# A change to a kernel

A Trainium2 kernel in raw Bass. Each change is traced through the code before it is run; then its result is given, and at the end why.

## The inputs

From the reference program:

~~~python
kernel_name = 'mk_perceiver_d1_seqx_r4_7b1e54'
~~~

The reference program's inputs, by name, type and shape:

~~~text
x: float32 [32, 32, 256]
ctx_1024: float32 [32, 257, 256]
mask_1x1xSxS2_ik1: int32 [1, 1, 32, 257]
L0_xattn_Wq: float32 [256, 256]
L0_xattn_bq: float32 [256]
L0_xattn_Wk: float32 [256, 256]
L0_xattn_bk: float32 [256]
L0_xattn_Wv: float32 [256, 256]
L0_xattn_bv: float32 [256]
L0_xattn_Wo: float32 [256, 256]
L0_xattn_bo: float32 [256]
L0_attn_W_Q: float32 [256, 256]
L0_attn_W_K: float32 [256, 256]
L0_attn_W_V: float32 [256, 256]
L0_attn_W_O: float32 [256, 256]
L0_ffn_router_w: float32 [256, 8]
L0_ffn_w0_kernel: float32 [8, 256, 1368]
L0_ffn_w1_kernel: float32 [8, 256, 1368]
L0_ffn_wo_kernel: float32 [8, 1368, 256]
~~~

## The kernel

This version passes the check below. Parts that the changes do not touch are left out, as marked.

~~~python
from contextlib import ExitStack
import concourse.bass as bass
from concourse import mybir
F32 = mybir.dt.float32
F32R = mybir.dt.float32r
I32 = mybir.dt.int32
ALU = mybir.AluOpType
ACT = mybir.ActivationFunctionType
X = mybir.AxisListType.X
P = 128
B, S, D = 32, 32, 256
SC = 257
NH, DH = 16, 16
KH = D // P
BT = P // S
TT = B // BT
HG = P // S
G = NH // HG
E, CAP = 8, 32
HF = 1368
HT = -(-HF // P)
SL = TT * CAP
WF = 3
SP_ = SL // P
EPS = 1e-5
RW, RH = 4, 3
EQ = 4
NT = EQ * HT
MASKED = -1e20
NC_ = 128 + 128 + 16 + 8 + 8 + 32 + 4 + 8 + 8 + 256
def constants():
# ... lines 32 to 34 left out
    before = (p[:, None] < p[None, :])
# ... lines 36 to 46 left out
    return table
def build(nc, x, ctx_in, mask, weights, xbq, xbk, xbv, xbo, router, w0, w1, wo, table, out):
    with ExitStack() as stack:
        program(nc, stack, x, ctx_in, mask, weights, xbq, xbk, xbv, xbo, router, w0, w1, wo, table, out)
def program(nc, stack, x, ctx_in, mask, weights, xbq, xbk, xbv, xbo, router, w0, w1, wo, table, out):
    def sb(name, shape, dt=F32, scope=stack):
        return scope.enter_context(nc.sbuf_tensor(name, shape, dt))
    def f(ap):
        return ap.bitcast(F32)
    tab = sb("tab", [P, NC_])
    at = [0]
    def column(n):
        at[0] += n
        return tab[:, at[0] - n:at[0]]
    ident, before = column(P), column(P)
# ... lines 62 to 65 left out
    WT_hi = sb("WT_hi", [P, 8, KH, D], F32R)
    WT_lo = sb("WT_lo", [P, 8, KH, D], F32R)
    x_sb = sb("x_sb", [P, TT, D])
# ... lines 69 to 71 left out
    VL_all = sb("VL_all", [P, TT, D], scope=crossed)
# ... lines 73 to 76 left out
    bo_row = sb("bo_row", [P, D])
    router_sb = sb("router_sb", [P, KH, E])
    C_all = sb("C_all", [P, TT, E * CAP])
# ... lines 80 to 82 left out
    mask_i = sb("mask_i", [P, SC], I32, early)
    mask_add = sb("mask_add", [P, SC], scope=early)
    QT = sb("QT", [P, KH, TT * P], scope=early)
    KLT = sb("KLT", [P, KH, B], scope=early)
    ctx_raw = sb("ctx_raw", [P, 4, KH, D], scope=early)
    prep = ExitStack()
    bias_raw = sb("bias_raw", [3 * KH, P], scope=prep)
    xn = sb("xn", [P, TT, D], scope=prep)
    bn = sb("bn", [P, TT, 6], scope=prep)
    mv = sb("mv", [P, TT, 2], scope=prep)
    rstd = sb("rstd", [P, TT], scope=prep)
    xnT_hi = sb("xnT_hi", [P, KH, TT * P], F32R, prep)
    xnT_lo = sb("xnT_lo", [P, KH, TT * P], F32R, prep)
    last_raw = sb("last_raw", [B, D], scope=prep)
    lastT_hi = sb("lastT_hi", [P, KH, B, S], F32R, prep)
    lastT_lo = sb("lastT_lo", [P, KH, B, S], F32R, prep)
    w_raw = sb("w_raw", [P, 8, KH, D], scope=prep)
    prep.close()
    ctxT_hi = sb("ctxT_hi", [P, 2, KH, 2 * P], F32R, early)
    ctxT_lo = sb("ctxT_lo", [P, 2, KH, 2 * P], F32R, early)
    KT = sb("KT", [P, 2, KH, SC + 1], scope=early)
    V = sb("V", [P, 4, 2, D], scope=early)
    Qb = sb("Qb", [P, 2, KH, HG, S], scope=early)
    Sc = sb("Sc", [P, 2, G, SC + 1], scope=early)
    Pr = sb("Pr", [P, 2, G, SC + 1], scope=early)
    nmax = sb("nmax", [P, 2, G], scope=early)
    PT = sb("PT", [P, 2, 2, G, P], scope=early)
    rinv = sb("rinv", [P, NH], scope=early)
    Ot = sb("Ot", [P, D], scope=early)
    OT_hi, OT_lo = sb("OT_hi", [P, KH, P], F32R, early), sb("OT_lo", [P, KH, P], F32R, early)
    ln_bn = {w: sb("ln_bn" + w, [P, 6], scope=early) for w in "bc"}
    ln_mv = {w: sb("ln_mv" + w, [P, 2], scope=early) for w in "bc"}
    ln_r = {w: sb("ln_r" + w, [P, 1], scope=early) for w in "bc"}
    y1, y2 = sb("y1", [P, D], scope=early), sb("y2", [P, D], scope=early)
    yT_hi, yT_lo = sb("yT_hi", [P, KH, P], F32R, early), sb("yT_lo", [P, KH, P], F32R, early)
    qk_s = sb("qk_s", [P, 2 * NH, DH], scope=early)
    qk = sb("qk", [P, 2 * D], scope=early)
    Vs = sb("Vs", [P, 2, NH, DH + 1], scope=early)
    kT = sb("kT", [P, KH, P], scope=early)
    qTb = sb("qTb", [P, KH, BT, HG, S], scope=early)
    sc2 = sb("sc2", [P, 2, 2, BT, S], scope=early)
    pr2 = sb("pr2", [P, 2, 2, BT, S], scope=early)
    mx2, inv2 = (sb(n, [P, NH], scope=early) for n in ("mx2", "inv2"))
    PTd = sb("PTd", [P, G, HG, BT, S], scope=early)
    O2 = sb("O2", [P, D], scope=early)
    O2T_hi, O2T_lo = sb("O2T_hi", [P, KH, P], F32R, early), sb("O2T_lo", [P, KH, P], F32R, early)
# ... lines 129 to 144 left out
    CT = sb("CT", [P, TT, 2, P])
    act = sb("act", [P, RH, SL])
    W2_hi, W2_lo = sb("W2_hi", [P, RW, D], F32R), sb("W2_lo", [P, RW, D], F32R)
    hid = sb("hid", [P, RH, SL])
    hid_hi, hid_lo = sb("hid_hi", [P, RW, SL], F32R), sb("hid_lo", [P, RW, SL], F32R)
    Y = sb("Y", [P, TT, 2, D])
    fin = sb("fin", [P, 4, D])
    bank = stack.enter_context(nc.psum_tensor("bank", [P, 8, 512], F32))
    bk = [bank[:, i, :] for i in range(8)]
    names = """const_in x_in bias_in bo_in last_in w_made w_hi w_lo router_in mask_in xbo_done
        ones_set maskb_set ln1_stats ln1_var ln1_rstd ln1_done
        first_made first_act first_dve
        ctx_turned ctx_hi ctx_lo k_made v_made k_ready kl_ready v_ready qb_ready s_made s_read
        p_ready sums_ready pt_made pt0_ready pt1_ready o_made o_read stats_moved
        a_inv a_last a_add a_norm a_oT_made a_oT_hi a_oT_lo a_wo_made a_x1
        b_bn b_mv b_var b_r b_y b_yT_made b_yT_hi b_yT_lo b_qk_made b_v_made b_cos b_sin b_rope b_v
        b_qkT_made b_kT b_qT b_s0_made b_s_made b_scaled b_max b_shift b_exp b_inv b_pT_made b_pT_act b_pT_dve b_o_made b_o
        b_oT_made b_oT_hi b_oT_lo b_wo_made b_x2
        c_bn c_mv c_var c_r c_y c_yT_made c_yT c_logits_made c_lg c_rounded c_kept r_dve r_shifted r_exp r_chosen r_pos_made r_slots r_first r_both r_disp
        r_x_made r_x_kept diag_zero
        split_act split_dve split_pool h_made gelu_done h_done hhi_done hlo_done y_made
        y_read_act y_read_dve ct_made ct_read comb_made fin_done out_done hi2 turns_ve turns_po""".split()
    sm = {n: stack.enter_context(nc.semaphore(n)) for n in names}
    w_in = [stack.enter_context(nc.semaphore(f"w_in{i}")) for i in range(8)]
    ctx_in_sem = [stack.enter_context(nc.semaphore(f"ctx_in{i}")) for i in range(4)]
    CH = [(0, 4), (4, 8), (8, HT)]
    raw_in = [stack.enter_context(nc.semaphore(f"raw_in{i}")) for i in range(len(CH))]
    def width(t):
        return min(P, HF - t * P)
    def product3(pe, dst, a_hi, a_lo, b_hi, b_lo, first, last):
        pe.matmul(dst, a_hi, b_lo, start=first, stop=False)
        pe.matmul(dst, a_lo, b_hi, start=False, stop=False)
        return pe.matmul(dst, a_hi, b_hi, start=False, stop=last)
    slots = [("bias", 0)] + [("w", i) for i in range(WF)] + [("lastT", 0), ("kl", 0)] + [("vl", c) for c in range(4)]
    slots += [("xT", c) for c in range(4)] + [("q", c) for c in range(4)]
    by_dve = [k in ("w", "xT", "lastT") for k, _ in slots]
    def free_slot(eng, n):
        if n >= 8:
            eng.wait_ge(sm["first_act"], n - 7)
            if any(by_dve[:n - 7]):
                eng.wait_ge(sm["first_dve"], sum(by_dve[:n - 7]))
    NS = len(slots)
    RAW_DMAS = [3, 3, 4]
    def split_ready(eng, e, t):
        for c, (t0, t1) in enumerate(CH):
            if t == t0:
                eng.wait_ge(raw_in[c], 16 * RAW_DMAS[c] * (e + 1))
    def exists(n, count):
        return not isinstance(n, int) or 0 <= n < count
    def beyond(n, least):
        return not isinstance(n, int) or n >= least
    def one(n):
        return slice(n, n + 1) if isinstance(n, int) else bass.ds(n, 1)
    def tile_of(array, t):
        return array[:, one(t), :].rearrange("p a n -> p (a n)")
    def halves(ap):
        return ap.rearrange("p (k n) -> p k n", k=KH)
    def front(t):
        return bk[1] if isinstance(t, int) and t == TT - 1 else bk[2]
    def back(t):
        return bk[5] if isinstance(t, int) and t == TT - 1 else bk[6]
    def values_of(t):
        return Vs[:, int(isinstance(t, int) and t == TT - 1)]
    BATCHES = [(0, TT - 2), (TT - 2, TT)]
    def late_weights(j, u):
        return {0: (3, 4), 1: (5, 6), 2: (7,)}.get(u, ()) if isinstance(j, int) and j == 0 else ()
    def pipeline(step):
        def run(eng):
            for j in range(3):
                step(j)
            with eng.Fori(3, TT - 1) as j:
                step(j)
            step(TT - 1)
        return run
    def wait_freed(eng, name, half_, n, ring):
        eng.wait_ge(sm[name], NT * half_ + max(n - ring + 1, 0) + 1)
    def done(half_, n):
        return NT * half_ + n + 2
    block_ = stack.enter_context(nc.Block())
    @block_.sync
    def _(sp):
        def load_weight(i):
            sp.dma_start(w_raw[:, i, :, :], weights[i].rearrange("(o p) n -> p o n", p=P)).then_inc(w_in[i], 16)
        sp.dma_start(tab[:, :], table).then_inc(sm["const_in"], 16)
        for i in range(WF):
            load_weight(i)
        sp.dma_start(last_raw[:, :], ctx_in[:, SC - 1, :]).then_inc(sm["last_in"], 16)
        for i, vec in enumerate((xbq, xbk, xbv)):
            sp.dma_start(bias_raw[KH * i:KH * i + KH, :], vec.rearrange("(k p) -> k p", p=P)).then_inc(sm["bias_in"], 16)
        sp.dma_start(x_sb[:, :, :], x.rearrange("(j b) s d -> (b s) j d", b=BT)).then_inc(sm["x_in"], 16)
        sp.dma_start(bo_row[:, :], xbo.rearrange("(a n) -> a n", a=1).broadcast_to([P, D])).then_inc(sm["bo_in"], 16)
        for h in range(HG):
            sp.dma_start(mask_i[h * S:(h + 1) * S, :], mask[0, 0]).then_inc(sm["mask_in"], 16)
        def load_ctx(j, first):
            for u in range(4):
                b = 4 * j + u
                if not first:
                    sp.wait_ge(sm["ctx_turned"], b - 3)
                src = ctx_in[bass.ds(b, 1), 0:2 * P, :] if not isinstance(b, int) else ctx_in[b:b + 1, 0:2 * P, :]
                sp.dma_start(ctx_raw[:, u, :, :], src.rearrange("a (t p) d -> p (a t) d", p=P)).then_inc(ctx_in_sem[u], 16)
        load_ctx(0, True)
        for i in range(WF, 8):
            load_weight(i)
        sp.dma_start(router_sb[:, :, :], router.rearrange("(k p) e -> p k e", p=P)).then_inc(sm["router_in"], 16)
        with sp.Fori(1, TT) as j:
            load_ctx(j, False)
        def load_expert(e, first):
            for c, (t0, t1) in enumerate(CH):
                if not first:
                    for s in ("split_act", "split_dve", "split_pool"):
                        sp.wait_ge(sm[s], HT * (e - 1) + t1 + 1)
                a, z = t0 * P, min(t1 * P, HF)
                for n, w in enumerate((w0, w1)):
                    src = w[bass.ds(e, 1), :, a:z] if not first else w[e:e + 1, :, a:z]
                    sp.dma_start(raw01[:, n, :, a:z], src.rearrange("a (k p) n -> p (a k) n", p=P)).then_inc(raw_in[c], 16)
                full = z // P * P
                src = wo[bass.ds(e, 1), a:full, :] if not first else wo[e:e + 1, a:full, :]
                sp.dma_start(raw2[:, t0:full // P, :], src.rearrange("a (t p) n -> p (a t) n", p=P)).then_inc(raw_in[c], 16)
                if full < z:
                    src = wo[bass.ds(e, 1), full:z, :] if not first else wo[e:e + 1, full:z, :]
                    sp.dma_start(raw2[0:z - full, HT - 1, :], src.rearrange("a p n -> p (a n)")).then_inc(raw_in[c], 16)
        sp.wait_ge(sm["o_read"], B)
        sp.wait_ge(sm["stats_moved"], B)
        load_expert(0, True)
        with sp.Fori(1, E) as e:
            load_expert(e, False)
        sp.wait_ge(raw_in[0], 16 * RAW_DMAS[0] * E)
        sp.sem_inc(raw_in[0], 16 * RAW_DMAS[0])
        out_v = out.rearrange("(j b) s d -> (b s) j d", b=BT)
        for j in range(TT):
            sp.wait_ge(sm["fin_done"], j + 1)
            sp.dma_start(out_v[:, j, :], fin[:, j % 4, :]).then_inc(sm["out_done"], 16)
        sp.wait_ge(sm["out_done"], 16 * TT)
    @block_.tensor
    def _(pe):
        pe.wait_ge(sm["const_in"], 16)
        for n, (kind, i) in enumerate(slots):
            dst = bk[n % 8]
            free_slot(pe, n)
            if kind == "bias":
                pe.wait_ge(sm["bias_in"], 48)
                last = pe.transpose(dst[:, 0:3 * KH], bias_raw[:, :], ident[0:3 * KH, 0:3 * KH])
            elif kind == "w":
# ... lines 288 to 298 left out
            elif kind == "q":
                t, n0 = i // 2, i % 2 * 512
                if i == 0:
                    pe.wait_ge(sm["first_act"], n)
                    pe.wait_ge(sm["first_dve"], sum(by_dve[:n]))
                for k in range(KH):
                    last = product3(pe, dst, WT_hi[:, 0, k, t * P:(t + 1) * P], WT_lo[:, 0, k, t * P:(t + 1) * P],
                                    xnT_hi[:, k, n0:n0 + 512], xnT_lo[:, k, n0:n0 + 512], k == 0, k == KH - 1)
            elif kind == "lastT":
                pe.wait_ge(sm["last_in"], 16)
                for k in range(KH):
                    last = pe.transpose(dst[:, k * B:(k + 1) * B], last_raw[:, k * P:(k + 1) * P], ident[0:B, 0:B])
            elif kind == "kl":
                pe.wait_ge(sm["first_act"], n)
                pe.wait_ge(sm["first_dve"], sum(by_dve[:n]))
                for t in range(KH):
                    for k in range(KH):
                        last = product3(pe, dst[:, t * B:(t + 1) * B], WT_hi[:, 1, k, t * P:(t + 1) * P],
                                        WT_lo[:, 1, k, t * P:(t + 1) * P], lastT_hi[:, k, :, 0], lastT_lo[:, k, :, 0],
                                        k == 0, k == KH - 1)
            elif kind == "vl":
                for h in range(2):
                    b = (2 * i + h) * BT
                    for k in range(KH):
                        hi, lo = lastT_hi[:, k, b:b + BT, :], lastT_lo[:, k, b:b + BT, :]
                        last = product3(pe, dst[:, h * D:(h + 1) * D], hi, lo, WT_hi[:, 2, k, :], WT_lo[:, 2, k, :],
                                        k == 0, k == KH - 1)
            last.then_inc(sm["first_made"], 1)
        pe.wait_ge(sm["first_act"], NS)
        pe.wait_ge(sm["first_dve"], sum(by_dve))
        def turn_ctx(b, r, landed):
            if not exists(b, B):
                return
            pe.wait_ge(ctx_in_sem[r], landed)
            if beyond(b, 4):
                pe.wait_ge(sm["pt1_ready"], b - 3)
# ... lines 335 to 411 left out
        def turn_weight(i):
            pe.wait_ge(w_in[i], 16)
            if i >= WF + 2:
                pe.wait_ge(sm["w_lo"], i - WF - 1)
            for k in range(KH):
                for o in range(KH):
                    last = pe.transpose(bk[(2, 6)[(i - WF) % 2]][:, k * D + o * P:k * D + (o + 1) * P],
                                        w_raw[:, i, o, k * P:(k + 1) * P], ident)
            last.then_inc(sm["w_made"], 1)
        def turn_cross(t):
            if not exists(t, TT):
                return
            pe.wait_ge(sm["a_norm"], t + 1)
            if isinstance(t, int) and t == 0:
                pe.wait_ge(sm["w_lo"], 8 - WF)
            if beyond(t, 1) and front(t) is bk[2]:
                pe.wait_ge(sm["b_scaled"], t)
            for k in range(KH):
                last = pe.transpose(front(t)[:, k * P:(k + 1) * P], Ot[:, k * P:(k + 1) * P], ident)
            last.then_inc(sm["a_oT_made"], 1)
        def project_cross(t):
            if not exists(t, TT):
                return
            pe.wait_ge(sm["a_oT_hi"], t + 1)
            pe.wait_ge(sm["a_oT_lo"], t + 1)
            for k in range(KH):
                last = product3(pe, front(t)[:, 0:D], OT_hi[:, k, :], OT_lo[:, k, :], WT_hi[:, 3, k, :], WT_lo[:, 3, k, :],
                                k == 0, k == KH - 1)
            last.then_inc(sm["a_wo_made"], 1)
        def turn_norm(t):
            if not exists(t, TT):
                return
            pe.wait_ge(sm["b_y"], t + 1)
            for k in range(KH):
                last = pe.transpose(front(t)[:, k * P:(k + 1) * P], y1[:, k * P:(k + 1) * P], ident)
            last.then_inc(sm["b_yT_made"], 1)
# ... lines 448 to 461 left out
        def turn_qk(t):
            if not exists(t, TT):
                return
            pe.wait_ge(sm["b_rope"], t + 1)
            pe.wait_ge(sm["b_v"], t + 1)
            for i in range(4):
                last = pe.transpose(front(t)[:, i * P:(i + 1) * P], qk[:, i * P:(i + 1) * P], ident)
            last.then_inc(sm["b_qkT_made"], 1)
# ... lines 470 to 483 left out
        def turn_self_probs(t):
            if not exists(t, TT):
                return
            pe.wait_ge(sm["b_exp"], t + 1)
            for g in range(G):
                last = pe.transpose(back(t)[:, g * P:(g + 1) * P], pr2[:, g % 2, g // 2, :, :], ident)
            last.then_inc(sm["b_pT_made"], 1)
# ... lines 491 to 501 left out
        def turn_self(t):
            if not exists(t, TT):
                return
            pe.wait_ge(sm["b_o"], t + 1)
            for k in range(KH):
                last = pe.transpose(back(t)[:, k * P:(k + 1) * P], O2[:, k * P:(k + 1) * P], ident)
            last.then_inc(sm["b_oT_made"], 1)
        def project_out(t):
            if not exists(t, TT):
                return
            pe.wait_ge(sm["b_oT_hi"], t + 1)
            pe.wait_ge(sm["b_oT_lo"], t + 1)
            for k in range(KH):
                last = product3(pe, back(t)[:, 0:D], O2T_hi[:, k, :], O2T_lo[:, k, :], WT_hi[:, 7, k, :], WT_lo[:, 7, k, :],
                                k == 0, k == KH - 1)
            last.then_inc(sm["b_wo_made"], 1)
        def turn_router(t):
            if not exists(t, TT):
                return
            pe.wait_ge(sm["c_y"], t + 1)
            for k in range(KH):
                last = pe.transpose(back(t)[:, k * P:(k + 1) * P], y2[:, k * P:(k + 1) * P], ident)
            last.then_inc(sm["c_yT_made"], 1)
        def logits(t):
            if not exists(t, TT):
                return
            pe.wait_ge(sm["c_yT"], t + 1)
            for k in range(KH):
                last = pe.matmul(back(t)[:, 0:E], yTf[:, k, :], router_sb[:, k, :], start=k == 0, stop=k == KH - 1)
            last.then_inc(sm["c_logits_made"], 1)
# ... lines 532 to 586 left out
        def positions(k):
            t0, t1 = BATCHES[k]
            n = (t1 - t0) * E
            pe.wait_ge(sm["r_chosen"], k + 1)
            pe.matmul(bk[0][:, 0:2 * n], before, chosen[:, :, t0:t1, :], start=True, stop=True)
            pe.matmul(bk[0][:, 2 * n:3 * n], ones[:, :], chosen[:, 0, t0:t1, :], start=True, stop=True)\
              .then_inc(sm["r_pos_made"], 1)
        def dispatch(t):
            pe.wait_ge(sm["c_kept"], t + 1)
            pe.wait_ge(sm["r_disp"], t + 1)
            if t >= 1:
                pe.wait_ge(sm["r_x_kept"], t)
            for i, src in enumerate((y_hi, y_lo)):
                for m in range(KH):
                    last = pe.matmul(bk[3 + i][:, m * D:(m + 1) * D], src[:, t, m * P:(m + 1) * P], disp[:, t % 2, :],
                                     start=True, stop=True)
            last.then_inc(sm["r_x_made"], 1)
        def turn_weights_of(i):
            if i >= 1:
                pe.wait_ge(sm["ct_read"], i)
            for q in range(4):
                t, k = 2 * i + q // 2, q % 2
                last = pe.transpose(bk[7][:, q * P:(q + 1) * P], C_all[:, t, k * P:(k + 1) * P], ident)
            last.then_inc(sm["ct_made"], 1)
# ... lines 611 to 708 left out
    def _(ac):
        for n, (kind, i) in enumerate(slots):
            src = bk[n % 8]
            ac.wait_ge(sm["first_made"], n + 1)
            if kind == "bias":
                last = ac.activation(bias_col[:, :], src[:, 0:3 * KH], ACT.Copy)
            elif kind == "w":
                last = ac.activation(WT_hi[:, i, :, :], src.rearrange("p (k n) -> p k n", k=KH), ACT.Copy)
            elif kind == "xT":
                last = ac.activation(xnT_hi[:, :, i * D:(i + 1) * D], src.rearrange("p (k n) -> p k n", k=KH), ACT.Copy)
            elif kind == "q":
                t, n0 = i // 2, i % 2 * 512
                last = ac.activation(QT[:, t, n0:n0 + 512], src, ACT.Identity, bias=bq_col[:, t:t + 1])
            elif kind == "lastT":
                last = ac.activation(lastT_hi[:, :, :, :].rearrange("p k b s -> p (k b) s"),
                                     src[:, 0:KH * B].unsqueeze(2).broadcast_to([P, KH * B, S]), ACT.Copy)
            elif kind == "kl":
                for t in range(KH):
                    last = ac.activation(KLT[:, t, :], src[:, t * B:(t + 1) * B], ACT.Identity, bias=bk_col[:, t:t + 1])
            elif kind == "vl":
                last = ac.activation(VL_all[:, 2 * i:2 * i + 2, :], src.rearrange("p (k n) -> p k n", k=2), ACT.Copy)
            last.then_inc(sm["first_act"], 1)
        def split_weight(i):
            ac.wait_ge(sm["w_made"], i - WF + 1)
            ac.activation(WT_hi[:, i, :, :], halves(bk[(2, 6)[(i - WF) % 2]]), ACT.Copy).then_inc(sm["w_hi"], 1)
        def split_ctx(b, r):
            if not exists(b, B):
                return
            ac.wait_ge(sm["ctx_turned"], b + 1)
            if beyond(b, 2):
                ac.wait_ge(sm["v_made"], b - 1)
            ac.activation(ctxT_hi[:, r % 2, :, :], halves(bk[0]), ACT.Copy).then_inc(sm["ctx_hi"], 1)
        def keep_keys(b, r):
            if not exists(b, B):
                return
            ac.wait_ge(sm["k_made"], b + 1)
            if beyond(b, 2):
                ac.wait_ge(sm["s_made"], 2 * b - 2)
            for t in range(KH):
                last = ac.activation(KT[:, r % 2, t, 0:2 * P], bk[1][:, t * D:(t + 1) * D], ACT.Identity,
                                     bias=bk_col[:, t:t + 1])
            last.then_inc(sm["k_ready"], 1)
        def keep_values(b, r):
            if not exists(b, B):
                return
            ac.wait_ge(sm["v_made"], b + 1)
            if beyond(b, 4):
                ac.wait_ge(sm["o_made"], b - 3)
            ac.activation(V[:, r % 4, :, :], bk[7].rearrange("p (t n) -> p t n", t=2), ACT.Copy)\
              .then_inc(sm["v_ready"], 1)
        def exps(b, r, gs):
            if not exists(b, B):
                return
            for g in gs:
                ac.wait_ge(sm["s_read"], 4 * b + g + 1)
                if g == 0 and beyond(b, 2):
                    ac.wait_ge(sm["pt_made"], 2 * b - 2)
                    ac.wait_ge(sm["stats_moved"], b - 1)
                ac.activation(Pr[:, r % 2, g, 0:SC], Sc[:, r % 2, g, 0:SC], ACT.Exp, bias=nmax[:, r % 2, g:g + 1],
                              scale=-1.0, accum_out=Pr[:, r % 2, g, SC:SC + 1]).then_inc(sm["p_ready"], 1)
        def keep_probs(b, r):
            if not exists(b, B):
                return
            ac.wait_ge(sm["pt_made"], 2 * b + 1)
            if beyond(b, 2):
                ac.wait_ge(sm["o_made"], b - 1)
            ac.activation(PT[:, r % 2, 0, :, :], bk[5].rearrange("p (g n) -> p g n", g=G), ACT.Copy)\
              .then_inc(sm["pt0_ready"], 1)
        def keep(t, made, dst, src, ready):
            if not exists(t, TT):
                return
            ac.wait_ge(sm[made], t + 1)
            if made == "b_v_made" and beyond(t, 1) and front(t) is bk[2]:
                ac.wait_ge(sm["b_o_made"], t)
            ac.activation(dst, src, ACT.Copy).then_inc(sm[ready], 1)
        def split_cross(t):
            if not exists(t, TT):
                return
            ac.wait_ge(sm["a_oT_made"], t + 1)
            for k in range(KH):
                last = ac.activation(OT_hi[:, k, :], front(t)[:, k * P:(k + 1) * P], ACT.Identity, bias=bv_col[:, k:k + 1])
            last.then_inc(sm["a_oT_hi"], 1)
        def keep_self_values(t):
            keep(t, "b_v_made", values_of(t)[:, :, 0:DH], front(t)[:, 0:D].rearrange("p (h d) -> p h d", d=DH), "b_v")
        def split_norm(t):
            keep(t, "b_yT_made", yT_hi[:, :, :], halves(front(t)[:, 0:D]), "b_yT_hi")
        def keep_self_keys(t):
            keep(t, "b_qkT_made", kT[:, :, :], halves(front(t)[:, D:2 * D]), "b_kT")
        def split_self(t):
            keep(t, "b_oT_made", O2T_hi[:, :, :], halves(back(t)[:, 0:D]), "b_oT_hi")
        def keep_router(t):
            keep(t, "c_yT_made", yTf[:, :, :], halves(back(t)[:, 0:D]), "c_yT")
        def keep_logits(t):
            if exists(t, TT):
                keep(t, "c_logits_made", tile_of(lg, t), back(t)[:, 0:E], "c_lg")
        def self_exp(t):
            if not exists(t, TT):
                return
            ac.wait_ge(sm["b_shift"], t + 1)
            if beyond(t, 1):
                ac.wait_ge(sm["b_pT_made"], t)
            ac.activation(pr2[:, :, :, :, :], sc2[:, :, :, :, :], ACT.Exp).then_inc(sm["b_exp"], 1)
# ... lines 811 to 855 left out
        def split(half_, n):
            if n >= NT:
                return
            e, t = EQ * half_ + n // HT, n % HT
            w = width(t)
            split_ready(ac, e, t)
            wait_freed(ac, "h_made", half_, n, RW)
            ac.activation(W01_hi[:, n % RW, :, :, 0:w].rearrange("p i k n -> p (i k) n"),
                          raw01[:, :, :, t * P:t * P + w].rearrange("p i k n -> p (i k) n"), ACT.Copy)\
              .then_inc(sm["split_act"], 1)
        def keep_expert(half_, q):
            ac.wait_ge(sm["y_made"], done(half_, HT * q + HT - 1))
            for g in range(2):
                dst = Y[q * CAP:(q + 1) * CAP, g::4, one(half_), :].rearrange("p h a n -> p (h a) n")
                last = ac.activation(dst, halves(bk[6 + q % 2][g * CAP:(g + 1) * CAP, :]), ACT.Copy)
            last.then_inc(sm["y_read_act"], 1)
# ... lines 872 to 875 left out
        def router_exp(k):
            t0, t1 = BATCHES[k]
            ac.wait_ge(sm["r_shifted"], k + 1)
            ac.activation(eq_[:, t0:t1, :], rest[:, t0:t1, :], ACT.Exp).then_inc(sm["r_exp"], 1)
        def keep_inputs(t):
            ac.wait_ge(sm["r_x_made"], t + 1)
            for i, dst in enumerate((XT_hi, XT_lo)):
                last = ac.activation(dst[:, :, :, t * CAP:(t + 1) * CAP],
                                     bk[3 + i].rearrange("p (k e c) -> p k e c", k=KH, e=E), ACT.Copy)
            last.then_inc(sm["r_x_kept"], 1)
        def keep_weights_of(i):
            ac.wait_ge(sm["ct_made"], i + 1)
            ac.activation(CT[:, 2 * i:2 * i + 2, :, :], bk[7].rearrange("p (t k n) -> p t k n", t=2, k=2), ACT.Copy)\
              .then_inc(sm["ct_read"], 1)
# ... lines 890 to 925 left out
        with ac.Fori(0, E // EQ) as half_:
            for n in range(NT):
# ... lines 928 to 933 left out
                wait_freed(ac, "y_made", half_, n, RW)
                ac.activation(hid_hi[0:w, n % RW, :], hid[0:w, n % RH, :], ACT.Copy).then_inc(sm["hhi_done"], 1)
                if n % HT == 2 and n > HT:
                    keep_expert(half_, n // HT - 1)
# ... lines 938 to 942 left out
    def _(ve):
        ve.memset(ones[:, :], 1.0)
        ve.memset(half[:, :], -0.5).then_inc(sm["ones_set"], 1)
        def low(n, kind, i):
            ve.wait_ge(sm["first_act"], n + 1)
            src = bk[n % 8]
            if kind == "w":
                hi, lo = WT_hi[:, i, :, :], WT_lo[:, i, :, :]
            elif kind == "xT":
                hi, lo = xnT_hi[:, :, i * D:(i + 1) * D], xnT_lo[:, :, i * D:(i + 1) * D]
            if kind == "lastT":
                hi, lo = (z[:, :, :, :].rearrange("p k b s -> p (k b) s") for z in (lastT_hi, lastT_lo))
                src = src[:, 0:KH * B].unsqueeze(2).broadcast_to([P, KH * B, S])
            else:
                src = halves(src)
            ve.tensor_tensor(lo, src, f(hi), ALU.subtract).then_inc(sm["first_dve"], 1)
        for n, (kind, i) in enumerate(slots):
            if kind in ("w", "lastT"):
                low(n, kind, i)
        ve.wait_ge(sm["x_in"], 16)
        for j in range(TT):
            ve.bn_stats(bn[:, j, :], x_sb[:, j, :]).then_inc(sm["ln1_stats"], 1)
        ve.wait_ge(sm["ln1_stats"], TT)
        for j in range(TT):
            ve.bn_aggr(mv[:, j, :], bn[:, j, :]).then_inc(sm["ln1_stats"], 1)
        ve.wait_ge(sm["ln1_stats"], 2 * TT)
        ve.tensor_scalar(mv[:, :, 1], mv[:, :, 1], EPS, None, ALU.add).then_inc(sm["ln1_var"], 1)
        ve.wait_ge(sm["ln1_rstd"], 1)
        for j in range(TT):
            ve.tensor_scalar(xn[:, j, :], x_sb[:, j, :], mv[:, j, 0:1], rstd[:, j:j + 1], ALU.subtract, ALU.mult)\
              .then_inc(sm["ln1_done"], 1)
        for n, (kind, i) in enumerate(slots):
            if kind == "xT":
                low(n, kind, i)
        ve.wait_ge(sm["mask_in"], 64)
        ve.tensor_scalar(mask_add[:, :], mask_i[:, :], 0.0, MASKED * 4.0, ALU.is_equal, ALU.mult).then_inc(sm["maskb_set"], 1)
        def split_weight(i):
            ve.wait_ge(sm["w_hi"], i - WF + 1)
            ve.tensor_tensor(WT_lo[:, i, :, :], halves(bk[(2, 6)[(i - WF) % 2]]), f(WT_hi[:, i, :, :]), ALU.subtract)\
              .then_inc(sm["w_lo"], 1)
        def split_ctx(b, r):
            if not exists(b, B):
                return
            ve.wait_ge(sm["ctx_hi"], b + 1)
            if beyond(b, 2):
                ve.wait_ge(sm["v_made"], b - 1)
            ve.tensor_tensor(ctxT_lo[:, r % 2, :, :], halves(bk[0]), f(ctxT_hi[:, r % 2, :, :]), ALU.subtract)\
              .then_inc(sm["ctx_lo"], 1)
# ... lines 991 to 1001 left out
        def rows_of(array, b, r):
            t = b // BT if isinstance(b, int) else (b - r) // BT
            return array[r * S:(r + 1) * S, one(t)]
        def keep_outputs(b, r):
            if not exists(b, B):
                return
            ve.wait_ge(sm["o_made"], b + 1)
            rows = rows_of(O_all, b, r).rearrange("p a n -> p (a n)").rearrange("p (g h d) -> p g h d", g=G, h=HG)
            for h in range(HG):
                src = bk[7][h * S:(h + 1) * S, 0:D].rearrange("p (g h d) -> p g h d", g=G, h=HG)[:, :, h, :]
                last = ve.tensor_copy(rows[:, :, h, :], src)
            last.then_inc(sm["o_read"], 1)
        def move_stats(b, r):
            ve.wait_ge(sm["p_ready"], 4 * b + 4)
            rows = rows_of(stat_all, b, r).rearrange("p a h k -> p (a h) k").rearrange("p (g h) k -> p g h k", h=HG)
            for h in range(HG):
                last = ve.tensor_copy(rows[:, :, h, :], Pr[h * S:(h + 1) * S, r % 2, :, SC - 1:SC + 1])
            last.then_inc(sm["stats_moved"], 1)
        def keep_probs(b, r, part):
            if not exists(b, B):
                return
            if part == 0:
                move_stats(b, r)
                return
            ve.wait_ge(sm["pt_made"], 2 * b + 2)
            if beyond(b, 2):
                ve.wait_ge(sm["o_made"], b - 1)
            ve.tensor_copy(PT[:, r % 2, 1, :, :], bk[0].rearrange("p (g n) -> p g n", g=G)).then_inc(sm["pt1_ready"], 1)
        def invert_sums(t):
            if not exists(t, TT):
                return
            ve.wait_ge(sm["stats_moved"], BT * t + BT)
            if beyond(t, 1):
                ve.wait_ge(sm["a_norm"], t)
            ve.sem_inc(sm["turns_ve"], 1)
            ve.reciprocal(rinv[:, :], stat_all[:, one(t), :, 1].rearrange("p a h -> p (a h)")).then_inc(sm["a_inv"], 1)
        def split_cross(t):
            if not exists(t, TT):
                return
            ve.wait_ge(sm["a_oT_hi"], t + 1)
            for k in range(KH):
                last = ve.scalar_tensor_tensor(out=OT_lo[:, k, :], in0=front(t)[:, k * P:(k + 1) * P], scalar=bv_col[:, k:k + 1],
                                               in1=f(OT_hi[:, k, :]), op0=ALU.add, op1=ALU.subtract)
            last.then_inc(sm["a_oT_lo"], 1)
        def add_and_norm(t, who, part):
# ... lines 1047 to 1057 left out
            added = ("a_x1", "b_x2")[who == "c"]
            ve.tensor_tensor(tile_of(x_sb, t), src[:, 0:D], tile_of(x_sb, t), ALU.add).then_inc(sm[added], 1)
            ve.wait_ge(sm[added], t + 1)
            if beyond(t, 1):
                ve.wait_ge(sm[who + "_y"], t)
            ve.sem_inc(sm["turns_ve"], 1)
            ve.bn_stats(ln_bn[who][:, :], tile_of(x_sb, t)).then_inc(sm[who + "_bn"], 1)
            ve.wait_ge(sm[who + "_bn"], t + 1)
            ve.sem_inc(sm["turns_ve"], 1)
            ve.bn_aggr(ln_mv[who][:, :], ln_bn[who][:, :]).then_inc(sm[who + "_mv"], 1)
            ve.wait_ge(sm[who + "_mv"], t + 1)
            ve.tensor_scalar(ln_mv[who][:, 1:2], ln_mv[who][:, 1:2], EPS, None, ALU.add).then_inc(sm[who + "_var"], 1)
        def low_parts(t, hi_done, lo, src, hi, ready):
            if not exists(t, TT):
                return
            ve.wait_ge(sm[hi_done], t + 1)
            ve.tensor_tensor(lo, src, f(hi), ALU.subtract).then_inc(sm[ready], 1)
        def split_norm(t):
            low_parts(t, "b_yT_hi", yT_lo[:, :, :], halves(front(t)[:, 0:D]), yT_hi[:, :, :], "b_yT_lo")
        def split_self(t):
            low_parts(t, "b_oT_hi", O2T_lo[:, :, :], halves(back(t)[:, 0:D]), O2T_hi[:, :, :], "b_oT_lo")
        def rotate(t):
# ... lines 1080 to 1085 left out
            turned = qk[:, :].rearrange("p (h d) -> p h d", d=DH)
            ve.tensor_tensor(turned, pq, cos16.unsqueeze(1).broadcast_to([P, 2 * NH, DH]), ALU.mult).then_inc(sm["b_cos"], 1)
            ve.tensor_tensor(qk_s[:, :, 0::2], pq[:, :, 1::2], nsin8.unsqueeze(1).broadcast_to([P, 2 * NH, DH // 2]),
                             ALU.mult)
# ... lines 1090 to 1116 left out
        def normalise(t):
            if not exists(t, TT):
                return
            ve.wait_ge(sm["b_o_made"], t + 1)
            sums = back(t)[:, 0:NH * (DH + 1)].rearrange("p (h d) -> p h d", d=DH + 1)
            ve.reciprocal(inv2[:, :], sums[:, :, DH]).then_inc(sm["b_inv"], 1)
            ve.wait_ge(sm["b_inv"], t + 1)
            ve.tensor_tensor(O2[:, :].rearrange("p (h d) -> p h d", d=DH), sums[:, :, 0:DH],
                             inv2[:, :].unsqueeze(2).broadcast_to([P, NH, DH]), ALU.mult).then_inc(sm["b_o"], 1)
        def spread_probs(t):
            if not exists(t, TT):
# ... lines 1128 to 1175 left out
        def chain(ins):
            ins.then_inc(sm["r_dve"], 1)
            count[0] += 1
            ve.wait_ge(sm["r_dve"], count[0])
        def batch(k):
            t = slice(*BATCHES[k])
            n = t.stop - t.start
            return t, n, (lambda a: a[:, t].unsqueeze(2).broadcast_to([P, n, E])), \
                (lambda a: a.unsqueeze(1).broadcast_to([P, n, E]))
        def shift_logits(k):
            t, n, per_expert, _ = batch(k)
            ve.wait_ge(sm["c_lg"], t.stop)
            chain(ve.tensor_reduce(rmax[:, t], lg[:, t, :], X, ALU.max))
            ve.tensor_tensor(rest[:, t, :], lg[:, t, :], per_expert(rmax), ALU.subtract).then_inc(sm["r_shifted"], 1)
        def gates_of(k):
            t, n, per_expert, _ = batch(k)
            ve.wait_ge(sm["r_exp"], k + 1)
            chain(ve.tensor_reduce(rsum[:, t], eq_[:, t, :], X, ALU.add))
            chain(ve.reciprocal(rinv_[:, t], rsum[:, t]))
            chain(ve.tensor_tensor(gates[:, t, :], eq_[:, t, :], per_expert(rinv_), ALU.mult))
# ... lines 1196 to 1221 left out
        def weigh(t):
            ve.tensor_scalar(C_all[:, t, :], slot_no, slot_of[:, 0, t:t + 1], gate[:, 0, t:t + 1], ALU.is_equal, ALU.mult)
            if t >= 2:
                ve.wait_ge(sm["r_both"], t - 1)
            ve.tensor_scalar(second[:, t % 2, :], slot_no, slot_of[:, 1, t:t + 1], gate[:, 1, t:t + 1],
                             ALU.is_equal, ALU.mult).then_inc(sm["r_first"], 1)
        def tokens_of(t):
            ve.wait_ge(sm["r_both"], t + 1)
            if t >= 2:
                ve.wait_ge(sm["r_x_made"], t - 1)
            ve.tensor_scalar(disp[:, t % 2, :], C_all[:, t, :], 0.0, None, ALU.not_equal).then_inc(sm["r_disp"], 1)
        y_, z = TT - 2, TT - 1
        keep_probs(B - 1, (B - 1) % 4, 0)
# ... lines 1235 to 1285 left out
        def split(half_, n):
            if n >= NT:
                return
            e, t = EQ * half_ + n // HT, n % HT
            w = width(t)
            split_ready(ve, e, t)
            ve.wait_ge(sm["split_act"], done(half_, n))
            wait_freed(ve, "h_made", half_, n, RW)
            ve.tensor_tensor(W01_lo[:, n % RW, :, :, 0:w].rearrange("p i k n -> p (i k) n"),
                             raw01[:, :, :, t * P:t * P + w].rearrange("p i k n -> p (i k) n"),
                             f(W01_hi[:, n % RW, :, :, 0:w]).rearrange("p i k n -> p (i k) n"), ALU.subtract)\
              .then_inc(sm["split_dve"], 1)
        def keep_expert(half_, q):
            ve.wait_ge(sm["y_made"], done(half_, HT * q + HT - 1))
            for g in range(2, 4):
                dst = Y[q * CAP:(q + 1) * CAP, g::4, one(half_), :].rearrange("p h a n -> p (h a) n")
                last = ve.tensor_copy(dst, halves(bk[6 + q % 2][g * CAP:(g + 1) * CAP, :]))
            last.then_inc(sm["y_read_dve"], 1)
# ... lines 1304 to 1328 left out
        for j in range(TT):
            ve.wait_ge(sm["comb_made"], j + 1)
            if j >= 4:
                ve.wait_ge(sm["out_done"], 16 * 4)
            ve.tensor_tensor(fin[:, j % 4, :], bk[j][:, 0:D], x_sb[:, j, :], ALU.add).then_inc(sm["fin_done"], 1)
    @block_.gpsimd
    def _(po):
        po.wait_ge(sm["ones_set"], 1)
        po.wait_ge(sm["ln1_var"], 1)
        po.tensor_tensor(rstd[:, :], mv[:, :, 1], half[:, :], ALU.pow).then_inc(sm["ln1_rstd"], 1)
        po.wait_ge(sm["const_in"], 16)
        po.wait_ge(sm["bo_in"], 16)
        po.wait_ge(sm["ln1_done"], TT)
        for j in range(TT):
            po.tensor_tensor(x_sb[:, j, :], x_sb[:, j, :], bo_row[:, :], ALU.add).then_inc(sm["xbo_done"], 1)
        po.wait_ge(sm["first_act"], NS)
        po.wait_ge(sm["first_dve"], sum(by_dve))
        def spread(b, r):
            if not exists(b, B):
                return
            if beyond(b, 2):
                po.wait_ge(sm["s_made"], 2 * b - 2)
            for_b = slice(b * S, (b + 1) * S) if isinstance(b, int) else bass.ds(b * S, S)
            po.tensor_tensor(Qb[:, r % 2, :, :, :], QT[:, :, for_b].unsqueeze(2).broadcast_to([P, KH, HG, S]),
                             block.unsqueeze(1).unsqueeze(3).broadcast_to([P, KH, HG, S]), ALU.mult)\
              .then_inc(sm["qb_ready"], 1)
            po.tensor_copy(KT[:, r % 2, :, 2 * P:SC], KLT[:, :, one(b)]).then_inc(sm["kl_ready"], 1)
        def by_head(ap):
            return ap.rearrange("p (h d) -> p h d", d=DH)
        def finish_cross(t):
            if not exists(t, TT):
                return
            if beyond(t, 1):
                po.wait_ge(sm["a_oT_made"], t)
            po.wait_ge(sm["a_inv"], t + 1)
            prob = stat_all[:, one(t), :, 0].rearrange("p a h -> p (a h)")
            po.tensor_tensor(by_head(Ot[:, :]), by_head(tile_of(VL_all, t)), prob.unsqueeze(2).broadcast_to([P, NH, DH]),
                             ALU.mult).then_inc(sm["a_last"], 1)
            po.wait_ge(sm["o_read"], BT * t + BT)
            po.wait_ge(sm["a_last"], t + 1)
            po.tensor_tensor(Ot[:, :], Ot[:, :], tile_of(O_all, t), ALU.add).then_inc(sm["a_add"], 1)
            po.wait_ge(sm["a_add"], t + 1)
            po.tensor_tensor(by_head(Ot[:, :]), by_head(Ot[:, :]), rinv[:, :].unsqueeze(2).broadcast_to([P, NH, DH]),
                             ALU.mult).then_inc(sm["a_norm"], 1)
        def rotate(t):
            if not exists(t, TT):
                return
            po.wait_ge(sm["b_cos"], t + 1)
            po.wait_ge(sm["b_sin"], t + 1)
            po.tensor_tensor(qk[:, :], qk[:, :], qk_s[:, :, :].rearrange("p h d -> p (h d)"), ALU.add).then_inc(sm["b_rope"], 1)
        def power(t, who):
            if not exists(t, TT):
                return
            po.wait_ge(sm[who + "_var"], t + 1)
            po.tensor_tensor(ln_r[who][:, :], ln_mv[who][:, 1:2], half[:, 0:1], ALU.pow).then_inc(sm[who + "_r"], 1)
        def keep_normed(t):
            if not exists(t, TT):
                return
            po.wait_ge(sm["c_y"], t + 1)
            po.sem_inc(sm["turns_po"], 1)
            po.tensor_copy(tile_of(y_hi, t), y2[:, :]).then_inc(sm["c_rounded"], 1)
            po.wait_ge(sm["c_rounded"], t + 1)
            po.tensor_tensor(tile_of(y_lo, t), y2[:, :], f(tile_of(y_hi, t)), ALU.subtract).then_inc(sm["c_kept"], 1)
        spread(0, 0)
        po.wait_ge(sm["xbo_done"], TT)
        def step(j):
            if isinstance(j, int) and j == 1:
                po.wait_ge(sm["w_lo"], 8 - WF)
                po.memset(PTd[:, :, :, :, :], 0.0)
                po.memset(Vs[:, :, :, DH:DH + 1], 1.0).then_inc(sm["diag_zero"], 1)
# ... lines 1399 to 1410 left out
        def add_choices(t):
            po.wait_ge(sm["r_first"], t + 1)
            po.tensor_tensor(C_all[:, t, :], C_all[:, t, :], second[:, t % 2, :], ALU.add).then_inc(sm["r_both"], 1)
        y_, z = TT - 2, TT - 1
        power(y_ - 1, "c")
# ... lines 1416 to 1444 left out
_SQUARE = ["L0_xattn_Wq", "L0_xattn_Wk", "L0_xattn_Wv", "L0_xattn_Wo", "L0_attn_W_Q", "L0_attn_W_K", "L0_attn_W_V",
           "L0_attn_W_O"]
_INS = ["x", "ctx_1024", "mask_1x1xSxS2_ik1", *_SQUARE, "L0_xattn_bq", "L0_xattn_bk", "L0_xattn_bv", "L0_xattn_bo",
        "L0_ffn_router_w", "L0_ffn_w0_kernel", "L0_ffn_w1_kernel", "L0_ffn_wo_kernel"]
def make(nc, arrays):
    ap = {n: nc.dram_tensor(f"in_{n}", a.shape, mybir.dt.from_np(a.dtype), kind="ExternalInput").ap()
          for n, a in arrays.items()}
    out = nc.dram_tensor("out", (B, S, D), F32, kind="ExternalOutput").ap()
    build(nc, ap["x"], ap["ctx_1024"], ap["mask_1x1xSxS2_ik1"], [ap[n] for n in _SQUARE], ap["L0_xattn_bq"],
          ap["L0_xattn_bk"], ap["L0_xattn_bv"], ap["L0_xattn_bo"], ap["L0_ffn_router_w"], ap["L0_ffn_w0_kernel"],
          ap["L0_ffn_w1_kernel"], ap["L0_ffn_wo_kernel"], ap["table"], out)
def kernel(**inputs):
    import numpy as _np
    import concourse.bacc as _bacc
    from concourse.bass_utils import run_bass_kernel_spmd as _run
    nc = _bacc.Bacc("TRN2", target_bir_lowering=False, num_devices=1)
    arrays = {n: _np.ascontiguousarray(inputs[n]) for n in _INS}
    arrays["table"] = constants()
    make(nc, arrays)
    r = _run(nc, [{f"in_{n}": a for n, a in arrays.items()}], core_ids=[0])
    return r.results[0]["out"]
~~~

## The check

Each version is built for the chip and then run in the instruction-level simulator with its race detector on. The run must end, and the outputs must be finite and agree with the reference within bounds. A version can fail by a data race, a semaphore race, a deadlock, NaN or inf, wrong values, a read of memory that it has not written, or a refusal by the build. The simulator fills memory that was never written with NaN and refuses most reads of bytes that still belong to an earlier tile. The race detector takes semaphore waits and drains, with what follows from them, as order. Queue order serves between TensorE's matmuls and transposes, except in the row-tile case below; on another engine it does not order a compute instruction's write after an earlier compute instruction's read, whatever the distance. It also counts as data races, when nothing orders them, two engines on one PSUM bank and 32-partition quadrant, reads included; two matmuls from different row tiles of one tiling mode into one bank and quadrant; and two Pool instructions in which different Q7 cores both read or both write the same 16 partitions, the cores being counted from each operand's start partition. A wait on an engine's compute instruction covers its earlier compute instructions. Most reads of SBUF or PSUM bytes last written under another tensor's name are refused, padding included.

## Change 1, to the kernel above

~~~diff
--- before.py
+++ after.py
@@ -94,8 +94,9 @@
     xnT_hi = sb("xnT_hi", [P, KH, TT * P], F32R, prep)
     xnT_lo = sb("xnT_lo", [P, KH, TT * P], F32R, prep)
     last_raw = sb("last_raw", [B, D], scope=prep)
-    lastT_hi = sb("lastT_hi", [P, KH, B, S], F32R, prep)
-    lastT_lo = sb("lastT_lo", [P, KH, B, S], F32R, prep)
+    lastT_hi = sb("lastT_hi", [P, KH, B], F32R, prep)
+    lastT_lo = sb("lastT_lo", [P, KH, B], F32R, prep)
+    sb("before_w_raw", [P, 2 * KH * B * (S - 1)], scope=prep)
     w_raw = sb("w_raw", [P, 8, KH, D], scope=prep)
     prep.close()
     ctxT_hi = sb("ctxT_hi", [P, 2, KH, 2 * P], F32R, early)
@@ -115,6 +116,7 @@
     ln_r = {w: sb("ln_r" + w, [P, 1], scope=early) for w in "bc"}
     y1, y2 = sb("y1", [P, D], scope=early), sb("y2", [P, D], scope=early)
     yT_hi, yT_lo = sb("yT_hi", [P, KH, P], F32R, early), sb("yT_lo", [P, KH, P], F32R, early)
+    vl = C_all[0:B, 0, :]
     qk_s = sb("qk_s", [P, 2 * NH, DH], scope=early)
     qk = sb("qk", [P, 2 * D], scope=early)
     Vs = sb("Vs", [P, 2, NH, DH + 1], scope=early)
@@ -151,7 +153,8 @@
     fin = sb("fin", [P, 4, D])
     bank = stack.enter_context(nc.psum_tensor("bank", [P, 8, 512], F32))
     bk = [bank[:, i, :] for i in range(8)]
-    names = """const_in x_in bias_in bo_in last_in w_made w_hi w_lo router_in mask_in xbo_done
+    vl_rows = nc.dram_tensor("vl_rows", (B, D), F32, kind="Internal").ap()
+    names = """const_in vl_out vl_in bias_in bo_in last_in w_made w_hi w_lo router_in mask_in xbo_done
         ones_set maskb_set ln1_stats ln1_var ln1_rstd ln1_done
         first_made first_act first_dve
         ctx_turned ctx_hi ctx_lo k_made v_made k_ready kl_ready v_ready qb_ready s_made s_read
@@ -165,6 +168,7 @@
         split_act split_dve split_pool h_made gelu_done h_done hhi_done hlo_done y_made
         y_read_act y_read_dve ct_made ct_read comb_made fin_done out_done hi2 turns_ve turns_po""".split()
     sm = {n: stack.enter_context(nc.semaphore(n)) for n in names}
+    x_in = [stack.enter_context(nc.semaphore(f"x_in{i}")) for i in range(TT // 2)]
     w_in = [stack.enter_context(nc.semaphore(f"w_in{i}")) for i in range(8)]
     ctx_in_sem = [stack.enter_context(nc.semaphore(f"ctx_in{i}")) for i in range(4)]
     CH = [(0, 4), (4, 8), (8, HT)]
@@ -175,7 +179,7 @@
         pe.matmul(dst, a_hi, b_lo, start=first, stop=False)
         pe.matmul(dst, a_lo, b_hi, start=False, stop=False)
         return pe.matmul(dst, a_hi, b_hi, start=False, stop=last)
-    slots = [("bias", 0)] + [("w", i) for i in range(WF)] + [("lastT", 0), ("kl", 0)] + [("vl", c) for c in range(4)]
+    slots = [("bias", 0)] + [("w", i) for i in range(WF)] + [("lastT", 0), ("kl", 0), ("vl", 0)]
     slots += [("xT", c) for c in range(4)] + [("q", c) for c in range(4)]
     by_dve = [k in ("w", "xT", "lastT") for k, _ in slots]
     def free_slot(eng, n):
@@ -226,15 +230,14 @@
         def load_weight(i):
             sp.dma_start(w_raw[:, i, :, :], weights[i].rearrange("(o p) n -> p o n", p=P)).then_inc(w_in[i], 16)
         sp.dma_start(tab[:, :], table).then_inc(sm["const_in"], 16)
+        x_v = x.rearrange("(j b) s d -> (b s) j d", b=BT)
+        for i in range(TT // 2):
+            sp.dma_start(x_sb[:, 2 * i:2 * i + 2, :], x_v[:, 2 * i:2 * i + 2, :]).then_inc(x_in[i], 16)
         for i in range(WF):
             load_weight(i)
         sp.dma_start(last_raw[:, :], ctx_in[:, SC - 1, :]).then_inc(sm["last_in"], 16)
         for i, vec in enumerate((xbq, xbk, xbv)):
             sp.dma_start(bias_raw[KH * i:KH * i + KH, :], vec.rearrange("(k p) -> k p", p=P)).then_inc(sm["bias_in"], 16)
-        sp.dma_start(x_sb[:, :, :], x.rearrange("(j b) s d -> (b s) j d", b=BT)).then_inc(sm["x_in"], 16)
-        sp.dma_start(bo_row[:, :], xbo.rearrange("(a n) -> a n", a=1).broadcast_to([P, D])).then_inc(sm["bo_in"], 16)
-        for h in range(HG):
-            sp.dma_start(mask_i[h * S:(h + 1) * S, :], mask[0, 0]).then_inc(sm["mask_in"], 16)
         def load_ctx(j, first):
             for u in range(4):
                 b = 4 * j + u
@@ -243,9 +246,18 @@
                 src = ctx_in[bass.ds(b, 1), 0:2 * P, :] if not isinstance(b, int) else ctx_in[b:b + 1, 0:2 * P, :]
                 sp.dma_start(ctx_raw[:, u, :, :], src.rearrange("a (t p) d -> p (a t) d", p=P)).then_inc(ctx_in_sem[u], 16)
         load_ctx(0, True)
+        sp.dma_start(bo_row[:, :], xbo.rearrange("(a n) -> a n", a=1).broadcast_to([P, D])).then_inc(sm["bo_in"], 16)
+        for h in range(HG):
+            sp.dma_start(mask_i[h * S:(h + 1) * S, :], mask[0, 0]).then_inc(sm["mask_in"], 16)
         for i in range(WF, 8):
             load_weight(i)
         sp.dma_start(router_sb[:, :, :], router.rearrange("(k p) e -> p k e", p=P)).then_inc(sm["router_in"], 16)
+        sp.wait_ge(sm["first_act"], 1 + [k for k, _ in slots].index("vl"))
+        sp.dma_start(vl_rows, vl).then_inc(sm["vl_out"], 16)
+        sp.wait_ge(sm["vl_out"], 16)
+        for j in range(TT):
+            src = vl_rows[BT * j:BT * j + BT, :].unsqueeze(1).broadcast_to([BT, S, D])
+            sp.dma_start(VL_all[:, j, :], src).then_inc(sm["vl_in"], 16)
         with sp.Fori(1, TT) as j:
             load_ctx(j, False)
         def load_expert(e, first):
@@ -314,15 +326,12 @@
                 for t in range(KH):
                     for k in range(KH):
                         last = product3(pe, dst[:, t * B:(t + 1) * B], WT_hi[:, 1, k, t * P:(t + 1) * P],
-                                        WT_lo[:, 1, k, t * P:(t + 1) * P], lastT_hi[:, k, :, 0], lastT_lo[:, k, :, 0],
+                                        WT_lo[:, 1, k, t * P:(t + 1) * P], lastT_hi[:, k, :], lastT_lo[:, k, :],
                                         k == 0, k == KH - 1)
             elif kind == "vl":
-                for h in range(2):
-                    b = (2 * i + h) * BT
-                    for k in range(KH):
-                        hi, lo = lastT_hi[:, k, b:b + BT, :], lastT_lo[:, k, b:b + BT, :]
-                        last = product3(pe, dst[:, h * D:(h + 1) * D], hi, lo, WT_hi[:, 2, k, :], WT_lo[:, 2, k, :],
-                                        k == 0, k == KH - 1)
+                for k in range(KH):
+                    last = product3(pe, dst[0:B, 0:D], lastT_hi[:, k, :], lastT_lo[:, k, :], WT_hi[:, 2, k, :],
+                                    WT_lo[:, 2, k, :], k == 0, k == KH - 1)
             last.then_inc(sm["first_made"], 1)
         pe.wait_ge(sm["first_act"], NS)
         pe.wait_ge(sm["first_dve"], sum(by_dve))
@@ -720,13 +729,12 @@
                 t, n0 = i // 2, i % 2 * 512
                 last = ac.activation(QT[:, t, n0:n0 + 512], src, ACT.Identity, bias=bq_col[:, t:t + 1])
             elif kind == "lastT":
-                last = ac.activation(lastT_hi[:, :, :, :].rearrange("p k b s -> p (k b) s"),
-                                     src[:, 0:KH * B].unsqueeze(2).broadcast_to([P, KH * B, S]), ACT.Copy)
+                last = ac.activation(lastT_hi[:, :, :], src[:, 0:KH * B].rearrange("p (k b) -> p k b", k=KH), ACT.Copy)
             elif kind == "kl":
                 for t in range(KH):
                     last = ac.activation(KLT[:, t, :], src[:, t * B:(t + 1) * B], ACT.Identity, bias=bk_col[:, t:t + 1])
             elif kind == "vl":
-                last = ac.activation(VL_all[:, 2 * i:2 * i + 2, :], src.rearrange("p (k n) -> p k n", k=2), ACT.Copy)
+                last = ac.activation(vl, src[0:B, 0:D], ACT.Copy)
             last.then_inc(sm["first_act"], 1)
         def split_weight(i):
             ac.wait_ge(sm["w_made"], i - WF + 1)
@@ -951,22 +959,23 @@
             elif kind == "xT":
                 hi, lo = xnT_hi[:, :, i * D:(i + 1) * D], xnT_lo[:, :, i * D:(i + 1) * D]
             if kind == "lastT":
-                hi, lo = (z[:, :, :, :].rearrange("p k b s -> p (k b) s") for z in (lastT_hi, lastT_lo))
-                src = src[:, 0:KH * B].unsqueeze(2).broadcast_to([P, KH * B, S])
+                hi, lo = lastT_hi[:, :, :], lastT_lo[:, :, :]
+                src = src[:, 0:KH * B].rearrange("p (k b) -> p k b", k=KH)
             else:
                 src = halves(src)
             ve.tensor_tensor(lo, src, f(hi), ALU.subtract).then_inc(sm["first_dve"], 1)
-        for n, (kind, i) in enumerate(slots):
-            if kind in ("w", "lastT"):
-                low(n, kind, i)
-        ve.wait_ge(sm["x_in"], 16)
         for j in range(TT):
+            if j % 2 == 0:
+                ve.wait_ge(x_in[j // 2], 16)
             ve.bn_stats(bn[:, j, :], x_sb[:, j, :]).then_inc(sm["ln1_stats"], 1)
         ve.wait_ge(sm["ln1_stats"], TT)
         for j in range(TT):
             ve.bn_aggr(mv[:, j, :], bn[:, j, :]).then_inc(sm["ln1_stats"], 1)
         ve.wait_ge(sm["ln1_stats"], 2 * TT)
         ve.tensor_scalar(mv[:, :, 1], mv[:, :, 1], EPS, None, ALU.add).then_inc(sm["ln1_var"], 1)
+        for n, (kind, i) in enumerate(slots):
+            if kind in ("w", "lastT"):
+                low(n, kind, i)
         ve.wait_ge(sm["ln1_rstd"], 1)
         for j in range(TT):
             ve.tensor_scalar(xn[:, j, :], x_sb[:, j, :], mv[:, j, 0:1], rstd[:, j:j + 1], ALU.subtract, ALU.mult)\
@@ -1360,6 +1369,8 @@
                 return
             if beyond(t, 1):
                 po.wait_ge(sm["a_oT_made"], t)
+            if isinstance(t, int) and t == 0:
+                po.wait_ge(sm["vl_in"], 16 * TT)
             po.wait_ge(sm["a_inv"], t + 1)
             prob = stat_all[:, one(t), :, 0].rearrange("p a h -> p (a h)")
             po.tensor_tensor(by_head(Ot[:, :]), by_head(tile_of(VL_all, t)), prob.unsqueeze(2).broadcast_to([P, NH, DH]),
~~~

### Trace

1. Hunks in order.
   - `lastT_hi`/`lastT_lo` shrink to [P,2,32], and pad `before_w_raw` is added before `w_raw`.
   - `vl = C_all[0:B, 0, :]` is a new view.
   - DRAM `vl_rows` is new. Semaphore `x_in` leaves the name list, and `vl_out`, `vl_in` and four `x_in` join.
   - `slots` gets one "vl" instead of four.
   - SP: the x load is split in four and moved up, and bo and mask loads move behind `load_ctx(0, True)`. A store of `vl` and eight broadcast loads into `VL_all` come before the ctx loop.
   - PE: "kl" and "vl" operands change.
   - ACT: lastT copy and vl copy change.
   - DVE: lastT operands change; LN statistics move before the w/lastT lows.
   - Pool: `finish_cross(0)` waits `vl_in`.

2. Space under `prep`. The old pair took 2·2·32·32·4 = 32768 B per partition. The new pair takes 2·256 = 512 B, and the pad 2·2·32·31·4 = 15872 B.
   The old pair should be checked again: one tensor is KH·B·S = 2048 elements, 8192 B, so the pair is 16384 B. And 512 + 15872 = 16384, so `w_raw` keeps its address. This matters because `turn_weight` reads it while early tensors already lie over the prep area. The pad is never accessed. `lastT_lo` moves inside the old range.

3. Can an early tensor overwrite the moved `lastT_lo` while it is read? Its readers are PE "kl" (slot 5) and "vl" (slot 6). ACT's and DVE's printed early-tensor writes follow PE results made after `pe.wait_ge(sm["first_act"], NS)`. Pool's `spread` follows its own wait on `NS`. Closed for printed writers; some step bodies are left out.

4. Slot numbering: bias 0, w 1–3, lastT 4, kl 5, vl 6, xT 7–10, q 11–14; NS = 15, and `sum(by_dve)` = 8. Bank reuse:
   - slot 8 (bank 0) needs first_act 1;
   - slot 9 (bank 1) needs 2 and first_dve 1;
   - slot 12 (bank 4) needs 5 and first_dve 4;
   - slot 14 (bank 6) needs 7, which is ACT's vl read.
   Slot 7 is the first user of bank 7. The first "q" waits first_act 11 and first_dve 8, covering all xT halves. Every ACT/DVE reader is finished before PE rewrites its bank.

5. Could ACT and DVE meet in one bank? `low` waits `first_act >= n + 1`, so bank n has already been read by ACT, and PE returns only after first_dve. No overlap there.

6. Does the DVE reordering close a cycle? DVE waits `x_in[0..3]`, fed by SP without any wait. It then writes `mv` and raises `ln1_var`, and Pool makes `rstd` after `ones_set` and `ln1_var`. DVE then does lows 1–3 and 4, which need first_act 2, 3, 4, 5. Those need PE slots 1–4, which use `w_in`, `last_in` and `ident`. PE's xT slots come after kl, and kl needs first_dve 4, reached before `ln1_done`. The exact xT wait is left out (lines 288–298), but the printed order has no loop back. First_dve still counts in slot order.

7. Statistics: j = 0 waits `x_in[0]`, j = 2 `x_in[1]`, j = 6 `x_in[3]`; each semaphore gets one 16. Tiles 2i and 2i+1 are exactly the chunk. Pool's in-place `x_sb` add waits `ln1_done` TT, so it inherits the x loads and follows DVE's reads. The `mv` and `bn` waits remain with their instructions.

8. The vl matmul: stationary `lastT_hi[:, k, :]` is [128,32], moving `WT_hi[:, 2, k, :]` is [128,256], and the output is bank 6, partitions 0–31, 256 columns. Group: k = 0 starts, k = 1 stops, six matmuls, one open group in that bank and quadrant. The operands are ready because kl on the same queue waited first_act 5 and first_dve 4 (w0–w2 and lastT). Stationary K = 128 in both, so there is one row tile.

9. ACT writes `vl` from bank 6, PSUM to SBUF on 32 partitions: legal. SP waits `first_act >= 1 + 6` = 7, reached only by ACT's in-order increments through the vl copy. The store to `vl_rows` is [32,256] to (32,256). SP then waits `vl_out` 16 before the reads; the Trainium skill's page "DMA: Bandwidth & Descriptors" says that a dependent DMA needs just such a completion wait.

10. Broadcast loads: j = 0 reads rows 0–3 and j = 7 rows 28–31. The source is [4,32,256] with a zero step on the middle dimension; the destination is [128,256]. Element counts agree (32768), and order b, then s, gives partition 32b+s, matching tile j's old meaning. Repeating in the source is allowed by that same skill page; the destination names each element once.
   Does `dma_start` accept ranks 3 and 2? Other printed DMAs match shapes, and the Trainium skill does not say; this is the residual build risk. The slowest dims are 4 and 128, so four engines serve, with few descriptors.

11. `VL_all` consumer: `finish_cross` on Pool. Pool waits `vl_in` 16·8 = 128 for integer t = 0, the sum of all eight loads, so no partial count can pass it. The pipeline runs steps 0, 1, 2 unrolled. Whether t = 0 comes as an integer depends on Pool's `step`, left out; a small offset from j gives it there. Later tiles follow on the same engine.

12. `C_all` reuse: `weigh(0)` writes the same rows on DVE much later. It lies behind `c_lg`, hence the router, norm and attention steps, hence `a_norm` of tile 0, hence `vl_in`, issued only after `vl_out`. So the store's read is ordered first, and so is ACT's write. No printed earlier access touches `C_all`.

13. SP stall: ctx batches 1–7 now start after `vl_out`. Everything needed for slot 6 (the table, x, bias, w0–2, last row) is loaded earlier, as are ctx 0, mask, bo and weights 3–7. `mask_in` still totals 64 and `bo_in` 16. No cycle follows from SP waiting on ACT.

14. Weighing. Semaphores grow by five, and the printed list leaves room. A hidden use of `sm["x_in"]` cannot be seen; its one printed wait was replaced. Values are the same products, once per batch row instead of 32 times. The riskiest new access is the read of `VL_all`, closed by `po.wait_ge(sm["vl_in"], 16 * TT)`; the mixed-rank DMA is the main remaining doubt. The forecast is a pass.

Verdict before the run: it passes the check (chance of passing: 84 in 100).

### Result

The version passed the check. It also gave the right result on a Trainium2 chip.

## Why change 1 passed

A near version failed with a data race:

~~~text
RaceCondition: Single-core race (core 0)
WRITE(nmax) without proper synchronization with prior op WRITE(w_raw) that updates w_in5 to 16, but this WRITE only waited on w_in5 >= 0. The prior op is SDMA packets on HWDGE queue of SP (qSPDynamicHW) engines 0,1,2,3,4,5,6,7,8,9,10,11,12,13,14,15 (#23 on engine 0).
Prior Instruction I-75 :  SP DMACopy out=[dt.float32@w_raw_set+2560:[[4096, 128], [256, 2], [1, 256]]] in=[dt.float32@in_L0_attn_W_K_set:[[256, 128], [32768, 2], [1, 256]]] queue=qSPDynamicHW mode=Copy oob_is_err=True cce_op=AluOpType.bypass single_packet=False ant_dge_precooked=True  update:S[w_in5]+=16
[cut]
~~~

From that version to this one:

~~~diff
--- before.py
+++ after.py
@@ -97,4 +97,5 @@
     lastT_hi = sb("lastT_hi", [P, KH, B], F32R, prep)
     lastT_lo = sb("lastT_lo", [P, KH, B], F32R, prep)
+    sb("before_w_raw", [P, 2 * KH * B * (S - 1)], scope=prep)
     w_raw = sb("w_raw", [P, 8, KH, D], scope=prep)
     prep.close()
@@ -116,5 +117,5 @@
     y1, y2 = sb("y1", [P, D], scope=early), sb("y2", [P, D], scope=early)
     yT_hi, yT_lo = sb("yT_hi", [P, KH, P], F32R, early), sb("yT_lo", [P, KH, P], F32R, early)
-    vl = y1[0:B, :]
+    vl = C_all[0:B, 0, :]
     qk_s = sb("qk_s", [P, 2 * NH, DH], scope=early)
     qk = sb("qk", [P, 2 * D], scope=early)
~~~

The tensors opened after `prep.close()` likely reuse the bytes of the `prep` tensors, while SP still loads weights 3 to 7 into `w_raw`. So the address of `w_raw` decides which early tensor meets an unfinished load. Shrinking `lastT_hi` and `lastT_lo` frees 16384 − 512 = 15872 B per partition; `sb("before_w_raw", [P, 2 * KH * B * (S - 1)], scope=prep)` takes exactly 3968 · 4 = 15872 B, so `w_raw` stays put.

Without it, the near version's message names WRITE(nmax) against the load of `w_raw` that raises `w_in5`, waited only `>= 0`. Summing printed shapes without padding, from the start of `prep`, weight 5 then lies at 37152–39200 and `nmax` at 39072–39104. With the pad `w_raw` starts at 42784, above `nmax`.

The pad then lays `y1` (50504–51528) over weights 3 and 4 (48928–53024), so ACT writing `vl` into `y1` could meet loads that its slot does not wait for (not run). `vl = C_all[0:B, 0, :]` avoids that, `C_all` lying outside `prep` and `early`. The deciding rule is the check's: the overlapping writes need a semaphore order.

The trace in hindsight. The forecast was right. Step 2 decided it: the pad keeps the address of `w_raw`. It did not go on to name which early tensors would otherwise meet the late loads, nor why `vl` sits in `C_all`; step 12 only checked its reuse.

False in step 2: "2·2·32·32·4 = 32768 B"; the product is 16384, as the step then corrects. False in step 3: "ACT's and DVE's printed early-tensor writes follow PE results made after" the `NS` wait; `QT`, `KLT` and `mask_add` are written without it, harmlessly, being declared before `prep`.

The result settles the mixed-rank DMA of step 10 and a hidden `sm["x_in"]` in step 14. Steps 3, 6 and 11 leaned on left-out lines.

To carry over. When a tensor shrinks in a scope whose bytes are reused while a later neighbour is still being loaded, recompute the neighbour's offset and list which early tensors now cover each load in flight.
